# A change to a kernel

A Trainium2 kernel in raw Bass. Each change is traced through the code before it is run; then its result is given, and at the end why.

## The inputs

From the reference program:

~~~python
kernel_name = 'mk_conv_preact_d2_conv_nhwc256_r4_dc814e'
~~~

The reference program's inputs, by name, type and shape:

~~~text
x: float32 [32, 32, 32, 64]
L0_conv_q: float32 [2, 16]
L0_conv_Wk: float32 [64, 32]
L0_conv_Wv: float32 [64, 32]
L0_conv_Wmlp: float32 [32, 4]
L0_conv_alpha: float32 []
L0_conv_We: float32 [4, 3, 3, 64, 64]
L0_conv_be: float32 [4, 64]
L1_conv_t_in_w: float32 [256, 64]
L1_conv_t_conv_w: float32 [128, 4]
L1_conv_t_conv_b: float32 [128]
L1_conv_t_xproj_w: float32 [36, 128]
L1_conv_t_dt_w: float32 [128, 4]
L1_conv_t_dt_b: float32 [128]
L1_conv_t_A_log: float32 [128, 16]
L1_conv_t_D: float32 [128]
L1_conv_t_out_w: float32 [64, 128]
L1_conv_d_in_w: float32 [256, 64]
L1_conv_d_conv_w: float32 [128, 4]
L1_conv_d_conv_b: float32 [128]
L1_conv_d_xproj_w: float32 [36, 128]
L1_conv_d_dt_w: float32 [128, 4]
L1_conv_d_dt_b: float32 [128]
L1_conv_d_A_log: float32 [128, 16]
L1_conv_d_D: float32 [128]
L1_conv_d_out_w: float32 [64, 128]
~~~

## The kernel

This version passes the check below. Parts that the changes do not touch are left out, as marked.

~~~python
from contextlib import ExitStack
import concourse.bass as bass
from concourse import mybir
IMAGES, SIDE, CH = 32, 32, 64
HEADS, DIM_HEAD, EXPERTS, STEPS = 2, 16, 4, 3
PIX = SIDE * SIDE // 2
ROWS2 = SIDE // 2
INNER, STATES, TAPS = 128, 16, 4
SEQS = PIX // SIDE
UNITS = IMAGES * 4
MAIN, ANTI = 3 * 128, 4 * 64
PHASES = 2 * STEPS
PAD = TAPS - 1
WIDE = SIDE + PAD
def build(nc, x_in, wk, q, wvT, wmlp, alpha, we, be, mamba_w, out, mid_x, mid_n):
# ... lines 16 to 19 left out
    def sb(name, shape, dt=f32):
        return ctx.enter_context(nc.sbuf_tensor(name, shape, dt))
    def sem(name):
        return ctx.enter_context(nc.semaphore(name))
    with ctx:
# ... lines 25 to 29 left out
        route = sb("route", [128, 2, 32])
# ... lines 31 to 38 left out
        gain = sb("gain", [128, 4])
# ... lines 40 to 56 left out
        wo = [sb(f"wo{m}", [128, CH]) for m in range(2)]
        two = range(2)
        early = dict(
            norm_in=[sb(f"norm_in{h}", [128, SEQS * WIDE]) for h in two],
            gate=[sb(f"gate{n}", [128, PIX]) for n in two],
            xconv=[sb(f"xconv{b}", [128, PIX]) for b in two],
            soft=sb("soft", [128, PIX]), relu=sb("relu", [128, PIX]),
            dt=[sb(f"dt{b}", [128, SEQS, SIDE]) for b in two],
            dtx=[sb(f"dtx{b}", [128, PIX]) for b in two],
            bc_rows=[sb(f"bc_rows{b}", [2 * STATES, PIX]) for b in two])
# ... lines 67 to 80 left out
        first_loads = [(wk_sb[:], wk), (q_sb[:], q.partition_broadcast(128)), (wv_sb[:], wvT), (wmlp_sb[:], wmlp),
                       (gain[:, 0:1], alpha.partition_broadcast(128))]
        BOTH, ONE = MAIN + 128, MAIN + 192
        expert_loads = [(be_sb[:], be), (we_sb[:, :, 0:MAIN], we[:, :, 0:MAIN])]
        for rows, moves in ((slice(0, 64), ((MAIN, 192), (MAIN + 64, MAIN), (ONE, BOTH))),
                            (slice(64, 128), ((MAIN, MAIN), (MAIN + 64, 128), (BOTH, BOTH)))):
            for to, source in moves:
                expert_loads.append((we_sb[rows, :, to:to + 64], we[rows, :, source:source + 64]))
        mamba_loads = []
        for m in range(2):
            w = mamba_w[m]
            halves = (wi_rows, wi_rows) if m == 0 else wi_cols
            mamba_loads += [(wc[m][:], w["conv"]), (wd[m][:], w["d"]),
                            (halves[0][0:CH, :], w["in"]), (halves[1][CH:128, :], w["in"]),
# ... lines 95 to 97 left out
        norm_rows = nc.dram_tensor("norm_rows", (IMAGES, 128, ROWS2 * WIDE), f32, kind="Internal").ap()
        with ExitStack() as memory:
            s1 = stage1(nc, ctx, memory, x_in, mid_x, norm_rows, dict(
                neg_swap=neg_swap, both_par=both_par, pick=pick, spread=spread, route=route, ones=ones,
                group_mean=group_mean, tie=tie, gain=gain, we=we_sb, be=be_sb,
# ... lines 103 to 112 left out
        def tap_diags(m):
            for k in range(TAPS):
                dg = nc.vector.tensor_scalar(tap_diag[m][:, k, :], ident[:], wc[m][:, k:k + 1], None, ALU.mult)
            dg.then_inc(diag_ready, 1)
        def prepare_vector(dve, part):
# ... lines 118 to 120 left out
            elif part == 1:
                tap_diags(1)
                for m in range(2):
                    nc.vector.tensor_scalar(d_diag[m][:], ident[:], wd[m][:], None, ALU.mult)
            elif part == 2:
                dve.wait_ge(taps_spread, 1)
                for pair in range(2):
                    for half in range(2):
                        rows, k = slice(CH * half, CH * half + CH), TAPS - 1 - 2 * pair - half
                        nc.vector.tensor_tensor(w_rows[rows, pair, :], wi_rows[rows, 0:INNER],
                                                p_conv[2][rows, INNER * k:INNER * k + INNER], ALU.mult)
            else:
                dve.wait_ge(taps_spread, 2)
                for n, half, k in ((0, 0, 3), (1, 0, 1), (1, 1, 2), (2, 1, 0), (3, 1, 3), (3, 0, 2), (4, 1, 1), (4, 0, 0)):
                    rows = slice(CH * half, CH * half + CH)
                    nc.vector.tensor_tensor(w_cols[rows, n, :], wi_cols[half][rows, 0:INNER],
                                            p_conv[3][rows, INNER * k:INNER * k + INNER], ALU.mult)
                dve.wait_ge(wdt_products, 2)
                dve.wait_ge(a_exp, 2)
                for m in range(2):
                    nc.vector.tensor_copy(wdt[m][:], p_conv[m][:, 0:128])
                    last = nc.vector.tensor_scalar(wa[m][:], wa[m][:], -1.0, None, ALU.mult)
# ... lines 143 to 154 left out
        def prepare_scalar(act):
            act.wait_ge(mamba_loaded, MAMBA)
            for m in range(2):
                nc.scalar.activation(wa[m][:], wa[m][:], ACT.Exp).then_inc(a_exp, 1)
# ... lines 159 to 196 left out
        def _(dve):
# ... lines 198 to 204 left out
            nc.vector.memset(route[:], 0.0).then_inc(dve_chain, 1)
# ... lines 206 to 208 left out
            nc.vector.memset(wi_cols[0][CH:128, :], 0.0)
            nc.vector.memset(wi_cols[1][0:CH, :], 0.0)
# ... lines 211 to 217 left out
            nc.vector.tensor_tensor(wk_sb[:], wk_sb[:], q_sb[:], ALU.mult).then_inc(dve_chain, 1)
# ... lines 219 to 221 left out
            for par in range(2):
                rows = slice(64 * par, 64 * par + 64)
                for n in range(HEADS):
                    at = 8 * par + 4 * n
                    nc.vector.tensor_scalar(route[rows, 0, at:at + EXPERTS], ones[rows, 0:EXPERTS],
                                            kq[rows, n:n + 1], DIM_HEAD ** -0.5, ALU.mult, ALU.mult)
            dve.wait_ge(small_products, 2)
            for par in range(2):
                rows = slice(64 * par, 64 * par + 64)
                for n in range(HEADS):
                    at = 8 * par + 4 * n
                    copied = nc.vector.tensor_copy(route[rows, 1, at:at + EXPERTS], p_conv[n][rows, 0:EXPERTS])
            copied.then_inc(route_ready, 1)
            nc.vector.tensor_scalar(gain[:, 2:3], gain[:, 0:1], 0.0, None, ALU.max).then_inc(dve_chain, 1)
            dve.wait_ge(dve_chain, 9)
            dve.wait_ge(gain_act, 3)
            nc.vector.tensor_tensor(gain[:, 3:4], gain[:, 1:2], gain[:, 2:3], ALU.add).then_inc(dve_chain, 1)
# ... lines 239 to 244 left out
        def _(act):
# ... lines 246 to 251 left out
            nc.scalar.activation(gain[:, 1:2], gain[:, 0:1], ACT.Abs).then_inc(gain_act, 1)
            act.wait_ge(gain_act, 1)
            nc.scalar.activation(gain[:, 1:2], gain[:, 1:2], ACT.Exp, scale=-1.0).then_inc(gain_act, 1)
            act.wait_ge(gain_act, 2)
            nc.scalar.activation(gain[:, 1:2], gain[:, 1:2], ACT.Ln, bias=1.0).then_inc(gain_act, 1)
# ... lines 257 to 283 left out
def stage1(nc, ctx, memory, x_in, mid_x, norm_rows, c):
# ... lines 285 to 287 left out
    TEAM = 4
    BODIES = IMAGES // (2 * TEAM)
    R = 128
    ZEROS, ZEROS_DVE = 2 * TEAM * 3, 4 * TEAM
    def sb(name, shape, dt=f32):
        return memory.enter_context(nc.sbuf_tensor(name, shape, dt))
    def sem(name):
        return ctx.enter_context(nc.semaphore(name))
    team, two = range(TEAM), range(2)
    fresh = [[sb(f"fresh_{g}{a}", [128, PIX]) for a in team] for g in two]
    xc, padded, w_mixed, x1, xn = [], [], [], [], []
    for g in two:
        xc.append([sb(f"xc_{g}{a}", [128, PIX]) for a in team])
        padded.append([sb(f"pad_{g}{a}", [128, ROWS2, SIDE + 2]) for a in team])
        w_mixed.append([sb(f"wm_{g}{a}", [128, MAIN + ANTI]) for a in team])
        if g == 0:
            mix0 = [sb(f"mix0_{b}", [128, MAIN + ANTI]) for b in two]
            map_all = sb("map_all", [128, TEAM, PIX])
            attn = sb("attn", [R, PIX])
            scrap = sb("scrap", [R, PIX])
            mod_w = sb("mod_w", [R, 128])
            map_rows = sb("map_rows", [2 * TEAM, PIX])
    above_rows = [sb(f"above_{a}", [128, ROWS2, SIDE + 2]) for a in team]
    below_rows = [sb(f"below_{a}", [128, ROWS2, SIDE + 2]) for a in team]
    for g in two:
        x1.append([sb(f"x1_{g}{a}", [128, PIX]) for a in team])
        xn.append([sb(f"xn_{g}{a}", [128, ROWS2, WIDE]) for a in team])
    map_scratch = nc.dram_tensor("map_scratch", (2 * TEAM, PIX), f32, kind="Internal").ap()
    stats = sb("stats", [128, TEAM, 6])
    moments = sb("moments", [128, TEAM, 2])
    gn = sb("gn", [128, 10, TEAM])
# ... lines 319 to 323 left out
    kmap = sb("kmap", [R, 1])
    ratio = sb("ratio", [R, 1])
    ratios = sb("ratios", [R, TEAM * EXPERTS])
    logit = sb("logit", [128, TEAM, EXPERTS])
    prob = sb("prob", [128, TEAM, EXPERTS])
    col = sb("col", [128, 6, TEAM])
    above = sb("above", [128, TEAM, EXPERTS, EXPERTS])
    equal = sb("equal", [128, TEAM, EXPERTS, EXPERTS])
    rank = sb("rank", [128, TEAM, EXPERTS])
    chosen = sb("chosen", [128, TEAM, EXPERTS])
    wsel = sb("wsel", [128, TEAM, EXPERTS])
    bias_e = sb("bias_e", [128, TEAM, EXPERTS])
    bias = [sb(f"bias_{g}", [128, TEAM]) for g in two]
    allowed = [sb(f"allowed_{g}", [128, TEAM, EXPERTS]) for g in two]
    penalty = [sb(f"penalty_{g}", [128, TEAM, EXPERTS]) for g in two]
    p_route = memory.enter_context(nc.psum_tensor("p_route", [128, 512], f32))
    p_conv = [memory.enter_context(nc.psum_tensor(f"p_conv{a}", [128, 512], f32)) for a in team]
    p_modul = memory.enter_context(nc.psum_tensor("p_modul", [128, 512], f32))
    p_value = memory.enter_context(nc.psum_tensor("p_value", [128, 512], f32))
    p_small = memory.enter_context(nc.psum_tensor("p_small", [128, 512], f32))
    P_SWAP, P_SUM, P_LOGIT = slice(0, 1), slice(8, 10), slice(16, 16 + TEAM * EXPERTS)
    P_MEAN, P_VAR = slice(0, TEAM), slice(16, 16 + TEAM)
    fresh_in = [sem(f"s1_fresh{g}") for g in two]
    x_loaded = [sem(f"s1_x_loaded{g}") for g in two]
    stored = [sem(f"s1_stored{g}") for g in two]
    gn_mean_in = sem("s1_gn_mean_in")
    gn_mean = sem("s1_gn_mean")
    gn_var_in = sem("s1_gn_var_in")
    gn_var = sem("s1_gn_var")
    gn_v = sem("s1_gn_v")
    gn_ln = sem("s1_gn_ln")
    gn_rs = sem("s1_gn_rs")
    gn_scale = sem("s1_gn_scale")
    x_norm = sem("s1_x_norm")
    x_out = sem("s1_x_out")
# ... lines 359 to 364 stand in the diff
    exp_done = sem("s1_exp_done")
    parts_ready = sem("s1_parts_ready")
    sum_done = sem("s1_sum_done")
    ratios_ready = sem("s1_ratios_ready")
    logit_done = sem("s1_logit_done")
    mod_w_ready = sem("s1_mod_w_ready")
# ... lines 371 to 377 stand in the diff
    scaled = sem("s1_scaled")
    mix_ready = sem("s1_mix_ready")
    w_ready = sem("s1_w_ready")
    padded_ready = sem("s1_padded_ready")
    shifted_ready = sem("s1_shifted_ready")
    conv_done = sem("s1_conv_done")
    zeroed = sem("s1_zeroed")
    zeroed_dve = sem("s1_zeroed_dve")
    link = sem("s1_link")
    route = c["route"]
    def ge(eng, s, value):
        if value > 0:
            eng.wait_ge(s, value)
    def each_phase(eng, slot):
        for i in range(BODIES):
            for k in range(PHASES):
                slot(i, k, i > 0 or k == PHASES - 1, i < BODIES - 1 or k < PHASES - 1)
    def norm_in_phase(i, k, before, after):
        if k == PHASES - 1:
            return (4 * i + 2, "in", 0) if after else None
        if k == 0:
            return (4 * i - 1 if before else 1, "in", 1)
        if k in (1, 2) and before:
            return (4 * i - 1 + k, "out", k - 1)
        return None
    def conv_taken(eng, i, k, a):
        if k < PHASES - 2:
            ge(eng, x_step, 16 * i + (4 * k + a + 1))
        else:
            ge(eng, x1_ready, 8 * i + (4 * (k - PHASES + 2) + a + 1))
    def fetch_fresh(sp, body, g):
        for a in team:
            sp.dma_start(fresh[g][a][:], x_in[2 * TEAM * body + TEAM * g + a]).then_inc(fresh_in[g], 16)
    def fetch_first(sp):
        for g in two:
            fetch_fresh(sp, 0, g)
    def store_x(sp, g, body=BODIES - 1):
        sp.wait_ge(x1_ready, 8 * body + 4 * g + 4)
        for a in team:
            sp.dma_start(mid_x[2 * TEAM * body + TEAM * g + a], x1[g][a][:]).then_inc(stored[g], 16)
    def store_norm(sp, g, body=BODIES - 1):
        sp.wait_ge(x_out, 2 * body + g + 1)
        for a in team:
            sp.dma_start(norm_rows[2 * TEAM * body + TEAM * g + a],
                         xn[g][a][:].rearrange("p j w -> p (j w)")).then_inc(stored[g], 16)
    def sync_program(sp):
        def fetch(body, g):
            for a in team:
# ... lines 426 to 438 stand in the diff
                sp.wait_ge(x_norm, 2 * i + k + 1)
                fetch_fresh(sp, i + 1, k)
            if k in (2, 3) and i:
                store_x(sp, k - 2, i - 1)
                store_norm(sp, k - 2, i - 1)
                sp.wait_ge(stored[k - 2], 32 * TEAM * i)
                fetch(i, k - 2)
        for g in two:
            fetch(0, g)
        each_phase(sp, slot)
    def p_gn(n):
        return p_small if n >= 4 * BODIES - 2 else p_modul
    def group_mean(pe, n, maps=0):
        pe.wait_ge(gn_mean_in, n + 1)
        ge(pe, map_ready, maps)
        nc.tensor.matmul(p_gn(n)[:, P_MEAN], c["group_mean"][:], moments[:, :, 0],
                         start=True, stop=True).then_inc(gn_mean, 1)
    def group_var(pe, n):
        pe.wait_ge(gn_var_in, n + 1)
        nc.tensor.matmul(p_gn(n)[:, P_VAR], c["group_mean"][:], gn[:, 2, :],
                         start=True, stop=True).then_inc(gn_var, 1)
    def conv_main(pe, i, k, a):
        g, P = k % 2, i * PHASES + k
# ... lines 462 to 475 left out
    def conv_anti(pe, i, k, a):
        g, P = k % 2, i * PHASES + k
        bank = p_conv[a]
        pe.wait_ge(shifted_ready, 4 * P + a + 1)
        for n, dx in enumerate((0, 2)):
            at = MAIN + 128 * n
            nc.tensor.matmul(bank[0:64, :], w_mixed[g][a][:, at:at + 64], above_rows[a][:, :, dx:dx + SIDE],
                             start=False, stop=(n == 1))
            mm = nc.tensor.matmul(bank[64:128, :], w_mixed[g][a][:, at + 64:at + 128], below_rows[a][:, :, dx:dx + SIDE],
                                  start=False, stop=(n == 1))
        mm.then_inc(conv_done, 1)
    def last_conv(pe, a):
        conv_main(pe, BODIES - 1, PHASES - 1, a)
        if a == 2:
            group_mean(pe, 4 * BODIES - 2)
        conv_anti(pe, BODIES - 1, PHASES - 1, a)
        if a == 2:
            group_var(pe, 4 * BODIES - 2)
    def last_norm(pe):
        group_mean(pe, 4 * BODIES - 1)
        group_var(pe, 4 * BODIES - 1)
    def tensor_program(pe, prepare):
        def scores(i, k):
            g, t = k % 2, k // 2
            P = i * PHASES + k
            ge(pe, parts_ready, P)
            if t == 0:
                pe.wait_ge(x_norm, 2 * i + g + 1)
# ... lines 504 to 513 stand in the diff
        def total(P):
            pe.wait_ge(parts_ready, P + 1)
            nc.tensor.matmul(p_small[:, P_SUM], c["both_par"][:], parts[:], start=True, stop=True).then_inc(sum_done, 1)
        def logits(P):
            pe.wait_ge(ratios_ready, P + 1)
            nc.tensor.matmul(p_small[:, P_LOGIT], c["ones"][:], ratios[:], start=True, stop=True).then_inc(logit_done, 1)
        def modulation(P):
            pe.wait_ge(mod_w_ready, P + 1)
            ge(pe, map_ready, P)
            nc.tensor.matmul(p_modul[:], mod_w[:], attn[:], start=True, stop=True).then_inc(modul_done, 1)
        def slot(i, k, before, after):
            norm = norm_in_phase(i, k, before, after)
            P = i * PHASES + k
            last = (i, k - 1) if k else (i - 1, PHASES - 1)
            runs_conv = k > 0 or before
            if runs_conv:
                conv_main(pe, *last, 0)
            scores(i, k)
            if runs_conv:
                conv_anti(pe, *last, 0)
            swap(P)
            if norm:
                group_mean(pe, norm[0], P)
# ... lines 537 to 561 left out
    def group_root(act, n):
# ... lines 563 to 565 left out
        nc.scalar.activation(gn[:, 5, :], gn[:, 4, :], ACT.Exp, scale=-0.5).then_inc(gn_rs, 1)
    def norm_apply(act, n, kind, pair):
        act.wait_ge(gn_scale, n + 1)
        for a in team:
            src, dst = ((fresh[pair][a][:], xc[pair][a][:]) if kind == "in" else
                        (x1[pair][a][:].rearrange("p (j w) -> p j w", w=SIDE), xn[pair][a][:, :, PAD:]))
            o = nc.scalar.activation(dst, src, ACT.Identity, scale=gn[:, 9, a:a + 1], bias=gn[:, 7, a:a + 1])
        o.then_inc(x_norm if kind == "in" else x_out, 1)
    def shift(act, P, g, a, pieces):
        if pieces[0] == 0:
            ge(act, conv_done, 4 * (P - 1) + a + 1)
# ... lines 577 to 591 left out
    def last_apply(act, g):
        norm_apply(act, 4 * BODIES - 2 + g, "out", g)
    def scalar_program(act, prepare):
        def step_out(i, k, a):
            g = k % 2
            act.wait_ge(conv_done, 4 * (i * PHASES + k) + a + 1)
            nc.scalar.activation(xc[g][a][:], p_conv[a][:], ACT.Identity,
                                 bias=bias[g][:, a:a + 1]).then_inc(x_step, 1)
        def scale_experts(P, a):
            ge(act, w_ready, 4 * P + a - 1)
            b = a % 2
            nc.scalar.mul(mix0[b][:], c["we"][:, 0, :], wsel[:, a, 0:1]).then_inc(scaled, 1)
        def slot(i, k, before, after):
            P, g = i * PHASES + k, k % 2
            norm = norm_in_phase(i, k, before, after)
            steps = 1 <= k <= PHASES - 2
            act.wait_ge(neg_top_ready, P + 1)
            ge(act, modul_done, P)
            nc.scalar.activation(attn[:], p_route[:], ACT.Exp, bias=neg_top[:],
                                 accum_out=parts[:, 1:2]).then_inc(exp_done, 1)
            if P:
                shift(act, P - 1, 1 - g, 1, (1, 2, 3))
            if steps:
# ... lines 615 to 631 stand in the diff
            if P:
                shift(act, P - 1, 1 - g, 3, (2, 3))
            act.wait_ge(wsel_ready, P + 1)
            scale_experts(P, 0)
            scale_experts(P, 1)
            if norm:
                norm_apply(act, *norm)
            if steps:
                step_out(i, k - 1, 2)
            scale_experts(P, 2)
            scale_experts(P, 3)
            if steps:
                step_out(i, k - 1, 3)
            shift(act, P, g, 0, range(4))
            shift(act, P, g, 1, (0,) if after else range(4))
        group_root(act, 0)
        norm_apply(act, 0, "in", 0)
        act.wait_ge(zeroed, ZEROS)
        each_phase(act, slot)
    def gpsimd_program(pool):
        for g in two:
            for a in team:
                nc.gpsimd.memset(padded[g][a][:, :, 0:1], 0.0).then_inc(zeroed, 1)
                nc.gpsimd.memset(padded[g][a][:, :, SIDE + 1:], 0.0).then_inc(zeroed, 1)
# ... lines 656 to 663 stand in the diff
                                        xc[g][a][:].rearrange("p (j w) -> p j w", j=ROWS2),
                                        ALU.mult).then_inc(padded_ready, 1)
        each_phase(pool, slot)
    n_links = [0]
    def chain(dve, ins):
        n_links[0] += 1
        ins.then_inc(link, 1)
        dve.wait_ge(link, n_links[0])
    def norm_moments(dve, src):
        for a in team:
            st = nc.vector.bn_stats(stats[:, a, :], src[a][:])
        chain(dve, st)
        nc.vector.memset(hold[:], 0.0)
        for a in team:
            ag = nc.vector.bn_aggr(moments[:, a, :], stats[:, a, :])
        ag.then_inc(gn_mean_in, 1)
    def norm_variance_in(dve, n, free=None):
        dve.wait_ge(gn_mean, n + 1)
        if free:
            ge(dve, *free)
        chain(dve, nc.vector.tensor_copy(gn[:, 0, :], p_gn(n)[:, P_MEAN]))
        chain(dve, nc.vector.tensor_tensor(gn[:, 1, :], moments[:, :, 0], gn[:, 0, :], ALU.subtract))
        chain(dve, nc.vector.tensor_tensor(gn[:, 2, :], gn[:, 1, :], gn[:, 1, :], ALU.mult))
        nc.vector.tensor_tensor(gn[:, 2, :], gn[:, 2, :], moments[:, :, 1], ALU.add).then_inc(gn_var_in, 1)
    def norm_variance(dve, n):
        dve.wait_ge(gn_var, n + 1)
        nc.vector.tensor_scalar(gn[:, 3, :], p_gn(n)[:, P_VAR], 1e-5, None, ALU.add).then_inc(gn_v, 1)
    def norm_scale(dve, n):
        dve.wait_ge(gn_rs, n + 1)
        for src_r, dst_r in ((5, 8), (8, 9)):
            chain(dve, nc.vector.tensor_tensor(gn[:, 6, :], gn[:, src_r, :], gn[:, src_r, :], ALU.mult))
            chain(dve, nc.vector.tensor_tensor(gn[:, 6, :], gn[:, 6, :], gn[:, 3, :], ALU.mult))
            chain(dve, nc.vector.tensor_scalar(gn[:, 6, :], gn[:, 6, :], -0.5, 1.5, ALU.mult, ALU.add))
            chain(dve, nc.vector.tensor_tensor(gn[:, dst_r, :], gn[:, 6, :], gn[:, src_r, :], ALU.mult))
        nc.vector.scalar_tensor_tensor(gn[:, 7, :], gn[:, 0, :], -1.0, gn[:, 9, :],
                                       ALU.mult, ALU.mult).then_inc(gn_scale, 1)
    def step_last(dve, i, g, some):
        k = 2 * (STEPS - 1) + g
        dve.wait_ge(x_loaded[g], 16 * TEAM * i + 16 * TEAM)
        for a in some:
            dve.wait_ge(conv_done, 4 * (i * PHASES + k) + a + 1)
            nc.vector.scalar_tensor_tensor(x1[g][a][:], p_conv[a][:], bias[g][:, a:a + 1], x1[g][a][:],
                                           ALU.add, ALU.add).then_inc(x1_ready, 1)
    def x1_complete(dve, i, g):
        dve.wait_ge(x1_ready, 8 * i + 4 * g + 4)
    def mix_first(dve, P, g, a):
        dve.wait_ge(scaled, 4 * P + a + 1)
# ... lines 711 to 721 stand in the diff
    def norm_first(dve):
        dve.wait_ge(fresh_in[0], 16 * TEAM)
        norm_moments(dve, fresh[0])
        norm_variance_in(dve, 0)
        norm_variance(dve, 0)
        norm_scale(dve, 0)
        for a in team:
            nc.vector.memset(above_rows[a][:, 0, :], 0.0).then_inc(zeroed_dve, 1)
            nc.vector.memset(above_rows[a][0:64, 1:, SIDE + 1:], 0.0).then_inc(zeroed_dve, 1)
            nc.vector.memset(below_rows[a][:, ROWS2 - 1, :], 0.0).then_inc(zeroed_dve, 1)
            nc.vector.memset(below_rows[a][64:128, :ROWS2 - 1, SIDE + 1:], 0.0).then_inc(zeroed_dve, 1)
    def last_vector(dve, part):
        last, n = (BODIES - 1, 1), 4 * BODIES - 1
        if part == 0:
            norm_moments(dve, x1[0])
            norm_variance_in(dve, n - 1, (x_out, 2 * BODIES - 2))
            norm_variance(dve, n - 1)
            norm_scale(dve, n - 1)
            step_last(dve, *last, (2, 3))
            x1_complete(dve, *last)
            norm_moments(dve, x1[1])
        elif part == 1:
# ... lines 744 to 748 left out
    def vector_program(dve, prepare):
        def slot(i, k, before, after):
            g, t = k % 2, k // 2
            P = i * PHASES + k
            runs_conv = k > 0 or before
            def late(stage, *images):
                if runs_conv:
                    for a in images:
                        stage(dve, P - 1, 1 - g, a)
            norm = norm_in_phase(i, k, before, after)
            if norm:
                number, kind, pair = norm
                body = i + 1 if k == PHASES - 1 else i
                src = fresh[pair] if kind == "in" else x1[pair]
                free = {5: (x_out, 2 * i), 0: (x_norm, 2 * i + 1), 1: (x_norm, 2 * i + 2), 2: (x_out, 2 * i - 1)}[k]
            if k == PHASES - 1:
                ending = (i, 0)
            elif k == 0 and before:
                ending = (i - 1, 1)
            else:
                ending = None
            if t == 0:
                nc.vector.memset(allowed[g][:], 1.0)
                chain(dve, nc.vector.memset(penalty[g][:], 0.0))
            if norm:
# ... lines 774 to 780 stand in the diff
                prepare(dve, 0)
            dve.wait_ge(swap_done, P + 1)
            dve.wait_ge(top_ready, P + 1)
            nc.vector.scalar_tensor_tensor(neg_top[:], top[:], -1.0, p_small[:, P_SWAP],
                                           ALU.mult, ALU.min).then_inc(neg_top_ready, 1)
            if 1 <= k <= 2 * (STEPS - 1):
                chain(dve, nc.vector.scalar_tensor_tensor(allowed[1 - g][:, :, 0:3], rank[:, :, 0:3], 0.5,
                                                     allowed[1 - g][:, :, 0:3], ALU.is_gt, ALU.mult))
                chain(dve, nc.vector.tensor_scalar(penalty[1 - g][:], allowed[1 - g][:], -1.0, 1e9, ALU.add, ALU.mult))
            if norm:
                norm_variance_in(dve, number, free)
# ... lines 792 to 797 stand in the diff
            late(mix_second, 2, 3)
            if P == 0:
# ... lines 800 to 814 stand in the diff
            chain(dve, nc.vector.tensor_tensor(logit[:], logit[:], penalty[g][:], ALU.add))
            chain(dve, nc.vector.reduce_max(col[:, 0, :], logit[:], X))
# ... lines 817 to 822 stand in the diff
            chain(dve, nc.vector.tensor_tensor(prob[:], prob[:], per_image(2), ALU.mult))
            w_e = prob[:].unsqueeze(3).broadcast_to([128, TEAM, EXPERTS, EXPERTS])
            w_j = prob[:].unsqueeze(2).broadcast_to([128, TEAM, EXPERTS, EXPERTS])
            nc.vector.tensor_tensor(above[:], w_j, w_e, ALU.is_gt)
            chain(dve, nc.vector.tensor_tensor(equal[:], w_j, w_e, ALU.is_equal))
            chain(dve, nc.vector.tensor_tensor(equal[:], equal[:],
                                          c["tie"][:].unsqueeze(1).broadcast_to([128, TEAM, EXPERTS, EXPERTS]), ALU.mult))
            chain(dve, nc.vector.tensor_tensor(above[:], above[:], equal[:], ALU.add))
            chain(dve, nc.vector.reduce_sum(rank[:], above[:], X))
            chain(dve, nc.vector.scalar_tensor_tensor(chosen[:], rank[:], 1.5, prob[:], ALU.is_lt, ALU.mult))
            chain(dve, nc.vector.reduce_sum(col[:, 3, :], chosen[:], X))
            chain(dve, nc.vector.tensor_scalar(col[:, 4, :], col[:, 3, :], 1e-9, None, ALU.add))
            chain(dve, nc.vector.reciprocal(col[:, 5, :], col[:, 4, :]))
            ge(dve, w_ready, 4 * P)
            nc.vector.tensor_tensor(wsel[:], chosen[:], per_image(5), ALU.mult).then_inc(wsel_ready, 1)
            dve.wait_ge(wsel_ready, P + 1)
            chain(dve, nc.vector.tensor_tensor(bias_e[:], wsel[:],
                                          c["be"][:].unsqueeze(1).broadcast_to([128, TEAM, EXPERTS]), ALU.mult))
            if ending:
                step_last(dve, *ending, (0, 1))
            chain(dve, nc.vector.reduce_sum(bias[g][:], bias_e[:], X))
            if norm:
# ... lines 845 to 852 stand in the diff
                step_last(dve, *ending, (3,))
                x1_complete(dve, *ending)
        dve.wait_ge(*c["experts_loaded"])
        each_phase(dve, slot)
        for stage in (mix_first, mix_second, mix_last):
            for a in (2, 3):
                stage(dve, PHASES * BODIES - 1, 1, a)
        step_last(dve, BODIES - 1, 1, (0, 1))
    return dict(
        fetch_first=fetch_first, store_x=store_x, store_norm=store_norm, sync=sync_program,
        tensor=tensor_program, last_conv=last_conv, last_norm=last_norm,
        scalar=scalar_program, last_shifts=last_shifts, last_root=last_root, last_apply=last_apply,
        gpsimd=gpsimd_program, norm_first=norm_first, vector=vector_program, last_vector=last_vector,
        p_conv=p_conv, x_norm=x_norm, conv_done=conv_done, w_ready=w_ready, padded_ready=padded_ready,
        map_ready=map_ready, map_stored=map_stored, exp_done=exp_done, parts_ready=parts_ready,
        modul_done=modul_done, x1_ready=x1_ready, stored=stored, gn_v=gn_v)
def stage2(nc, ctx, memory, mid_x, norm_rows, out, c, early, s1):
    f32, bf16 = mybir.dt.float32, mybir.dt.bfloat16
    ACT, ALU = mybir.ActivationFunctionType, mybir.AluOpType
    ident, wi_rows, wi_cols, w_rows, w_cols, d_diag, wcb, wbc, wdt, wdtb, wa, wo = (
        c[k] for k in ("ident", "wi_rows", "wi_cols", "w_rows", "w_cols", "d_diag", "wcb", "wbc", "wdt", "wdtb", "wa", "wo"))
    N = STATES
    HALF = SIDE // 2
# ... lines 876 to 890 left out
    def sb(name, shape, dt=f32):
        return memory.enter_context(nc.sbuf_tensor(name, shape, dt))
    def ps(name):
        return memory.enter_context(nc.psum_tensor(name, [128, 512], f32))
    def sem(name):
        return ctx.enter_context(nc.semaphore(name))
    two, four = range(2), range(4)
# ... lines 898 to 900 left out
    bc_all = [sb(f"bc_all{k}", [128, CHUNK, 2, PIX]) for k in range(FREE_EARLY)]
    pool_drive = [sb(f"pool_drive{b}", [128, 2, PIX]) for b in two]
    decays = sb("decays", [128, DEEP, PIX])
    bc_all += [sb(f"bc_all{k}", [128, CHUNK, 2, PIX]) for k in range(FREE_EARLY, CHUNKS - 1)]
    state = sb("state", [128, DEEP, PIX])
    read = sb("read", [128, DEEP, PIX])
    bc_all.append(sb(f"bc_all{CHUNKS - 1}", [128, CHUNK, 2, PIX]))
    gate = early["gate"] + [sb(f"gate{n}", [128, PIX]) for n in (2, 3)]
    rows_out = sb("rows_out", [128, SIDE, ROWS2])
    gated = [sb(f"gated{b}", [128, PIX]) for b in two]
    cols_in = sb("cols_in", [128, SIDE, ROWS2 + 2])
    resid = sb("resid", [128, PIX])
    result = sb("result", [128, ROWS2, SIDE])
    bc_scratch = [nc.dram_tensor(f"bc_scratch{b}", (STATES, 2, PIX), f32, kind="Internal").ap() for b in two]
# ... lines 915 to 920 left out
    norm_loaded = [sem(f"norm_loaded{h}") for h in two]
# ... lines 922 to 952 left out
    def ge(eng, s, value):
        if value > 0:
            eng.wait_ge(s, value)
# ... lines 956 to 976 left out
    def store_rows(sp, u):
        b = u % 2
        sp.wait_ge(rows_copied, u + 1)
        for j in two:
            sp.dma_start(bc_scratch[b][:, j, :], bc_rows[b][STATES * j:STATES * j + STATES, :]).then_inc(rows_stored, 16)
        sp.wait_ge(rows_stored, 32 * u + 32)
    def spread_chunk(sp, u, k):
        ge(sp, read_done, PAIRS * u + k + 1 - PAIRS)
        part = bc_scratch[u % 2][CHUNK * k:CHUNK * k + CHUNK].rearrange("s j n -> (s j n)")
        sp.dma_start(bc_all[k][:].rearrange("p s j n -> p (s j n)"),
                     part.partition_broadcast(128)).then_inc(bc_loaded[k], 16)
# ... lines 988 to 999 left out
    def fetch_norm(sp, image, before):
        for h in two:
            ge(sp, z_done, before + h)
            rows = norm_rows[image, CH * h:CH * h + CH, :]
            sp.dma_start(norm_in[h][0:CH, :], rows).then_inc(norm_loaded[h], 16)
            sp.dma_start(norm_in[h][CH:128, 1:], rows[:, 0:SEQS * WIDE - 1]).then_inc(norm_loaded[h], 16)
# ... lines 1006 to 1009 left out
    def sync_program(sp):
# ... lines 1011 to 1016 left out
        for u in range(1, UNITS):
# ... lines 1018 to 1021 left out
            if u == 1:
                for g in two:
# ... lines 1024 to 1038 left out
    def project_conv(pe, u, unit):
# ... lines 1040 to 1044 left out
        ge(pe, left, u - 2)
        ge(pe, rows_copied, u)
        if m == ROWS:
            for pair in two:
                mm = nc.tensor.matmul(p_a[:], w_rows[:, pair, :],
                                      rows_of(half)[:, :, PAD - 2 * pair:PAD - 2 * pair + SIDE],
                                      start=(pair == 0), stop=(pair == 1))
        else:
            for p, terms in ((0, ((0, 0), (1, 1), (2, 2))), (1, ((3, 0), (4, 1)))):
                for n, shift in terms:
                    mm = nc.tensor.matmul(p_a[:, 256 * p:256 * p + 256], w_cols[:, n, :],
                                          cols_in[:, HALF * half:HALF * half + HALF, 2 - shift:2 - shift + ROWS2],
                                          start=(shift == 0), stop=((n, shift) == terms[-1]))
        mm.then_inc(conv_done, 1)
    def project_z(pe, u, unit):
        m, half, _ = unit
        ge(pe, dt_ready, u)
        if m == ROWS:
            nc.tensor.matmul(p_b[:], wi_rows[0:CH, INNER:], rows_of(half)[0:CH, :, PAD:],
                             start=True, stop=True).then_inc(z_done, 1)
        else:
            for p in two:
                mm = nc.tensor.matmul(p_b[:, 256 * p:256 * p + 256], wi_cols[p][:, INNER:],
                                      cols_in[:, HALF * half:HALF * half + HALF, 2:], start=True, stop=True)
            mm.then_inc(z_done, 1)
# ... lines 1070 to 1084 left out
    def project_in(pe, h):
        if h == 0:
# ... lines 1087 to 1089 left out
            pe.wait_ge(s1["map_ready"], 24)
# ... lines 1091 to 1095 left out
    def tensor_program(pe):
        def add_skip(u, b, unit):
            ge(pe, gated_done, u)
# ... lines 1099 to 1102 left out
        def project_out(u, b, unit, rows_used):
# ... lines 1104 to 1106 left out
            if m == ROWS:
                mm = nc.tensor.matmul(p_a[CH * half:CH * half + CH, :], wo[0][:], gated[b][:],
                                      start=True, stop=True)
            else:
# ... lines 1111 to 1115 left out
                for p in two:
                    mm = nc.tensor.matmul(p_a[CH * p:CH * p + CH, 0:256], wo[1][:], by_parity[:, :, p],
                                          start=False, stop=True)
            mm.then_inc(proj_done, 1)
# ... lines 1120 to 1154 left out
    def silus(act, u, b, unit):
        m = unit[0]
        act.wait_ge(conv_done, u + 1)
        ge(act, skip_added, u - 1)
        ge(act, dtx_ready, u - 1)
        nc.scalar.activation(same_shape(xconv[b][:], m), in_order(p_a, m), ACT.Silu,
                             bias=wcb[m][:]).then_inc(xconv_ready, 1)
        act.wait_ge(z_done, u + 1)
        ge(act, gated_done, u - 3)
# ... lines 1164 to 1168 left out
    def copy_rows(act, u, b):
        ge(act, rows_stored, 32 * (u - 1))
        act.wait_ge(bc_done, u + 1)
        nc.scalar.copy(bc_rows[b][:], p_a[0:2 * STATES, :]).then_inc(rows_copied, 1)
    def copy_dt(act, u, b):
        act.wait_ge(dt_summed, u + 1)
        ge(act, decay_done, N * (u - 1))
        nc.scalar.copy(dt[b][:].rearrange("p q t -> p (q t)"), p_b[:]).then_inc(dt_ready, 1)
    def copy_dtx(act, u, b):
        act.wait_ge(dtx_ready, u + 1)
        ge(act, drive_done, len(BY_DVE) * u)
        nc.scalar.copy(p_dtx[:], dtx[b][:]).then_inc(dtx_copied, 1)
    def soft_step(act, u, m, k):
        if k == 0:
            act.wait_ge(dtraw_done, u + 1)
            ge(act, dt_summed, u)
            nc.scalar.activation(soft[:], p_b[:], ACT.Abs, bias=wdtb[m][:]).then_inc(soft_steps, 1)
            nc.scalar.activation(relu[:], p_b[:], ACT.Relu, bias=wdtb[m][:]).then_inc(relu_done, 1)
        elif k == 1:
            act.wait_ge(soft_steps, 3 * u + 1)
            nc.scalar.activation(soft[:], soft[:], ACT.Exp, scale=-1.0).then_inc(soft_steps, 1)
        else:
            act.wait_ge(soft_steps, 3 * u + 2)
            nc.scalar.activation(soft[:], soft[:], ACT.Ln, bias=1.0).then_inc(soft_steps, 1)
    def decay(act, u, b, m, s):
        if s == 0:
            act.wait_ge(dt_ready, u + 1)
        ge(act, scan_done, PAIRS * u + s // 2 + 1 - DEEP // 2)
        nc.scalar.activation(decays[:, s % DEEP, :].rearrange("p (q t) -> p q t", t=SIDE)[:, :, 1:],
                             dt[b][:, :, 1:], ACT.Exp, scale=wa[m][:, s:s + 1]).then_inc(decay_done, 1)
    def move_drive(act, u, s):
        n = BY_POOL.index(s)
        act.wait_ge(pool_drive_done, len(BY_POOL) * u + n + 1)
        ge(act, scan_done, PAIRS * u + s // 2 - 1)
# ... lines 1203 to 1217 left out
    def scalar_program(act, last_root, last_apply):
        def leave_rows(u, b, unit):
            _, half, image = unit
            rows = slice(CH * half, CH * half + CH)
# ... lines 1222 to 1224 left out
            ge(act, cols_ready, image)
            nc.scalar.copy(rows_out[rows, :, :].rearrange("p w j -> p j w"),
                           p_a[rows, :].rearrange("p (j w) -> p j w", w=SIDE)).then_inc(left, 1)
        def leave_cols(u, unit):
            _, half, image = unit
            act.wait_ge(proj_done, u + 1)
            ge(act, out_stored, 16 * image)
# ... lines 1232 to 1281 left out
    def gpsimd_program(pool):
        def read_states(u, b, s):
            pool.wait_ge(bc_loaded[s // CHUNK], 16 * u + 16)
            ge(pool, y_added, N * u + s + 2 - DEEP)
# ... lines 1286 to 1288 left out
            nc.gpsimd.tensor_tensor(read[:, s % DEEP:s % DEEP + 2, :], state[:, s % DEEP:s % DEEP + 2, :],
                                    bc_all[s // CHUNK][:, :, 1, :], ALU.mult).then_inc(read_done, 1)
        def make_dtx(u, b):
            pool.wait_ge(dt_ready, u + 1)
            ge(pool, dtx_copied, u - 1)
            nc.gpsimd.tensor_tensor(dtx[b][:], dt[b][:].rearrange("p q t -> p (q t)"), xconv[b][:],
                                    ALU.mult).then_inc(dtx_ready, 1)
        def make_drive(u, b, s):
# ... lines 1297 to 1300 left out
            ge(pool, drive_moved, len(BY_POOL) * (u - 1) + n + 1)
            nc.gpsimd.tensor_tensor(pool_drive[n][:], dtx[b][:].unsqueeze(1).broadcast_to([128, 2, PIX]),
                                    bc_all[s // CHUNK][:, :, 0, :], ALU.mult).then_inc(pool_drive_done, 1)
# ... lines 1304 to 1317 left out
    def zero_decays(dve):
        dve.wait_ge(s1["padded_ready"], 96)
        dve.wait_ge(s1["map_stored"], 16 * 24)
        dve.wait_ge(s1["modul_done"], 24)
        nc.vector.memset(decays[:].rearrange("p s (q t) -> p s q t", t=SIDE)[:, :, :, 0:1], 0.0).then_inc(decay_zeroed, 1)
    def vector_program(dve, last_norm):
        def make_drives(u, p):
# ... lines 1325 to 1327 left out
            ge(dve, scan_done, PAIRS * u + p - 1)
            nc.vector.tensor_tensor(p_drive[:, 2 * (p % 2):2 * (p % 2) + 2, :], bc_all[p][:, :, 0, :],
                                    p_dtx[:].unsqueeze(1).broadcast_to([128, 2, PIX]), ALU.mult).then_inc(drive_done, 1)
        def scan_pair(u, p):
# ... lines 1332 to 1336 left out
            ge(dve, read_done, PAIRS * u + p + 1 - DEEP // 2)
            at = 2 * p % DEEP
            nc.vector.tensor_tensor_scan(state[:, at:at + 2, :].rearrange("p s n -> p (s n)"),
                                         decays[:, at:at + 2, :].rearrange("p s n -> p (s n)"),
                                         p_drive[:, 2 * (p % 2):2 * (p % 2) + 2, :].rearrange("p s n -> p (s n)"), 0.0,
                                         ALU.mult, ALU.add).then_inc(scan_done, 1)
        def apply_gate(u, b, unit):
            dve.wait_ge(y_added, N * u + N)
            dve.wait_ge(gate_ready, u + 1)
            ge(dve, proj_done, u - 1)
            nc.vector.tensor_tensor(gated[b][:], gate[gate_of(unit)][:], p_y[:], ALU.mult).then_inc(gated_done, 1)
        def slot(u, b, before, unit, after, later):
            if u == 1:
                for g in two:
                    dve.wait_ge(s1["stored"][g], STORED)
                nc.vector.memset(cols_in[:, :, 0:2], 0.0).then_inc(padded, 1)
            for half in two:
# ... lines 1354 to 1376 left out
def kernel(**inputs):
# ... lines 1378 to 1384 left out
    def give(name, a):
        a = np.ascontiguousarray(a)
        arrays[name] = a
        return nc.dram_tensor(name, a.shape, f32, kind="ExternalInput").ap()
# ... lines 1389 to 1427 left out
~~~

## The check

Each version is built for the chip and then run in the instruction-level simulator with its race detector on. The run must end, and the outputs must be finite and agree with the reference within bounds. A version can fail by a data race, a semaphore race, a deadlock, NaN or inf, wrong values, a read of memory that it has not written, or a refusal by the build. The simulator fills memory that was never written with NaN and refuses most reads of bytes that still belong to an earlier tile.

## Change 1, to the kernel above

~~~diff
--- before.py
+++ after.py
@@ -359,6 +359,8 @@
     x_step = sem("s1_x_step")
     x1_ready = sem("s1_x1_ready")
     score_done = sem("s1_score_done")
+    ratio_ready = sem("s1_ratio_ready")
+    value_done = sem("s1_value_done")
     top_ready = sem("s1_top_ready")
     swap_done = sem("s1_swap_done")
     neg_top_ready = sem("s1_neg_top_ready")
@@ -371,7 +373,7 @@
     modul_done = sem("s1_modul_done")
     map_ready = sem("s1_map_ready")
     map_stored = sem("s1_map_stored")
-    map_loaded = sem("s1_map_loaded")
+    map_loaded = [sem(f"s1_map_loaded{a}") for a in team]
     wexp_in = sem("s1_wexp_in")
     wexp_done = sem("s1_wexp_done")
     wsel_ready = sem("s1_wsel_ready")
@@ -426,13 +428,15 @@
                 sp.dma_start(x1[g][a][:], x_in[2 * TEAM * body + TEAM * g + a]).then_inc(x_loaded[g], 16)
         def spread_map(P):
             sp.wait_ge(map_ready, P + 1)
+            for a in team:
+                ge(sp, map_loaded[a], 32 * P)
             sp.dma_start(map_scratch[:], map_rows[:]).then_inc(map_stored, 16)
             ge(sp, padded_ready, 4 * P)
             sp.wait_ge(map_stored, 16 * P + 16)
-            for h in two:
-                rows = map_scratch[TEAM * h:TEAM * h + TEAM].rearrange("a n -> (a n)")
-                sp.dma_start(map_all[CH * h:CH * h + CH, :, :].rearrange("p a n -> p (a n)"),
-                             rows.partition_broadcast(CH)).then_inc(map_loaded, 16)
+            for a in team:
+                for h in two:
+                    sp.dma_start(map_all[CH * h:CH * h + CH, a, :],
+                                 map_scratch[TEAM * h + a].partition_broadcast(CH)).then_inc(map_loaded[a], 16)
         def slot(i, k, before, after):
             spread_map(i * PHASES + k)
             if k in (0, 1) and after and i < BODIES - 1:
@@ -504,10 +508,11 @@
             for a in team:
                 if t:
                     pe.wait_ge(x_step, 16 * i + (4 * (k - 2) + a + 1))
-                nc.tensor.matmul(p_route[32 * a:32 * a + 32, :], route[:, 0, :], xc[g][a][:], start=True, stop=True)
+                nc.tensor.matmul(p_route[32 * a:32 * a + 32, :], route[:, 0, :], xc[g][a][:],
+                                 start=True, stop=True).then_inc(score_done, 1)
             for a in team:
-                mm = nc.tensor.matmul(p_value[32 * a:32 * a + 32, :], route[:, 1, :], xc[g][a][:], start=True, stop=True)
-            mm.then_inc(score_done, 1)
+                nc.tensor.matmul(p_value[32 * a:32 * a + 32, :], route[:, 1, :], xc[g][a][:],
+                                 start=True, stop=True).then_inc(value_done, 1)
         def swap(P):
             pe.wait_ge(top_ready, P + 1)
             nc.tensor.matmul(p_small[:, P_SWAP], c["neg_swap"][:], top[:], start=True, stop=True).then_inc(swap_done, 1)
@@ -615,17 +620,17 @@
                 step_out(i, k - 1, 0)
             if P:
                 shift(act, P - 1, 1 - g, 2, range(4))
+            act.wait_ge(wexp_in, P + 1)
+            nc.scalar.activation(prob[:], logit[:], ACT.Exp, scale=1.0 / 1.5).then_inc(wexp_done, 1)
+            act.wait_ge(modul_done, P + 1)
+            ge(act, map_stored, 16 * P)
+            nc.scalar.activation(map_rows[:], p_modul[0:2 * TEAM, :], ACT.Identity, bias=1.0).then_inc(map_ready, 1)
+            if steps:
+                step_out(i, k - 1, 1)
             if norm:
                 group_root(act, norm[0])
             if P:
                 shift(act, P - 1, 1 - g, 3, (0, 1))
-            act.wait_ge(wexp_in, P + 1)
-            nc.scalar.activation(prob[:], logit[:], ACT.Exp, scale=1.0 / 1.5).then_inc(wexp_done, 1)
-            if steps:
-                step_out(i, k - 1, 1)
-            act.wait_ge(modul_done, P + 1)
-            ge(act, map_stored, 16 * P)
-            nc.scalar.activation(map_rows[:], p_modul[0:2 * TEAM, :], ACT.Identity, bias=1.0).then_inc(map_ready, 1)
             if P == 0:
                 prepare(act)
                 act.wait_ge(*c["experts_loaded"])
@@ -656,8 +661,8 @@
                 nc.gpsimd.memset(xn[g][a][:, :, 0:PAD], 0.0).then_inc(zeroed, 1)
         def slot(i, k, before, after):
             P, g = i * PHASES + k, k % 2
-            pool.wait_ge(map_loaded, 32 * P + 32)
             for a in team:
+                pool.wait_ge(map_loaded[a], 32 * P + 32)
                 ge(pool, conv_done, 4 * (P - 2) + a + 1)
                 nc.gpsimd.tensor_tensor(padded[g][a][:, :, 1:SIDE + 1],
                                         map_all[:, a, :].rearrange("p (j w) -> p j w", j=ROWS2),
@@ -711,11 +716,11 @@
         nc.vector.scalar_tensor_tensor(mix0[a % 2][:], c["we"][:, 1, :], wsel[:, a, 1:2], mix0[a % 2][:],
                                        ALU.mult, ALU.add).then_inc(mix_ready, 1)
     def mix_second(dve, P, g, a):
-        dve.wait_ge(mix_ready, 8 * P + (1, 2, 5, 6)[a])
+        dve.wait_ge(mix_ready, 8 * P + (1, 3, 5, 6)[a])
         nc.vector.scalar_tensor_tensor(mix0[a % 2][:], c["we"][:, 2, :], wsel[:, a, 2:3], mix0[a % 2][:],
                                        ALU.mult, ALU.add).then_inc(mix_ready, 1)
     def mix_last(dve, P, g, a):
-        dve.wait_ge(mix_ready, 8 * P + (3, 4, 7, 8)[a])
+        dve.wait_ge(mix_ready, 8 * P + (2, 4, 7, 8)[a])
         ge(dve, conv_done, 4 * (P - 2) + a + 1)
         nc.vector.scalar_tensor_tensor(w_mixed[g][a][:], c["we"][:, 3, :],
                                        wsel[:, a, 3:4], mix0[a % 2][:], ALU.mult, ALU.add).then_inc(w_ready, 1)
@@ -774,7 +779,7 @@
                 if kind == "in":
                     dve.wait_ge(fresh_in[pair], 16 * TEAM * body + 16 * TEAM)
                 norm_moments(dve, src)
-            dve.wait_ge(score_done, P + 1)
+            dve.wait_ge(score_done, TEAM * P + TEAM)
             nc.vector.reduce_max(top[:], p_route[:], X).then_inc(top_ready, 1)
             late(mix_first, 2, 3)
             if P == 0:
@@ -792,6 +797,7 @@
             if P == 0:
                 prepare(dve, 1)
             dve.wait_ge(exp_done, P + 1)
+            dve.wait_ge(value_done, TEAM * P + TEAM)
             nc.vector.tensor_tensor_reduce(
                 out=scrap[:], in0=p_value[:], in1=attn[:], scale=1.0, scalar=0.0,
                 op0=ALU.mult, op1=ALU.add, accum_out=parts[:, 0:1]).then_inc(parts_ready, 1)
@@ -800,15 +806,15 @@
                 prepare(dve, 2)
             dve.wait_ge(sum_done, P + 1)
             chain(dve, nc.vector.reciprocal(r[:], p_small[:, P_SUM][:, 1:2]))
-            chain(dve, nc.vector.tensor_tensor(ratio[:], p_small[:, P_SUM][:, 0:1], r[:], ALU.mult))
+            nc.vector.tensor_tensor(ratio[:], p_small[:, P_SUM][:, 0:1], r[:], ALU.mult).then_inc(ratio_ready, 1)
+            chain(dve, nc.vector.tensor_scalar(kmap[:], r[:], float(PIX), c["gain"][:, 3:4], ALU.mult, ALU.mult))
+            dve.wait_ge(ratio_ready, P + 1)
             nc.vector.tensor_scalar(ratios[:], c["pick"][:].rearrange("p a e -> p (a e)"), ratio[:], None, ALU.mult).then_inc(ratios_ready, 1)
             if norm:
                 norm_variance(dve, number)
-            late(mix_last, 2)
-            chain(dve, nc.vector.tensor_scalar(kmap[:], r[:], float(PIX), c["gain"][:, 3:4], ALU.mult, ALU.mult))
             ge(dve, modul_done, P)
             nc.vector.tensor_scalar(mod_w[:], c["spread"][:], kmap[:], None, ALU.mult).then_inc(mod_w_ready, 1)
-            late(mix_last, 3)
+            late(mix_last, 2)
             dve.wait_ge(logit_done, P + 1)
             chain(dve, nc.vector.tensor_tensor(logit[:], p_small[:, P_LOGIT].rearrange("p (a e) -> p a e", e=EXPERTS),
                                           allowed[g][:], ALU.mult))
@@ -817,6 +823,7 @@
             def per_image(j):
                 return col[:, j, :].unsqueeze(2).broadcast_to([128, TEAM, EXPERTS])
             nc.vector.tensor_tensor(logit[:], logit[:], per_image(0), ALU.subtract).then_inc(wexp_in, 1)
+            late(mix_last, 3)
             dve.wait_ge(wexp_done, P + 1)
             chain(dve, nc.vector.reduce_sum(col[:, 1, :], prob[:], X))
             chain(dve, nc.vector.reciprocal(col[:, 2, :], col[:, 1, :]))
@@ -845,8 +852,8 @@
                 norm_scale(dve, number)
             if P == 0:
                 prepare(dve, 3)
-            for stage in (mix_first, mix_second, mix_last):
-                for a in (0, 1):
+            for a in (0, 1):
+                for stage in (mix_first, mix_second, mix_last):
                     stage(dve, P, g, a)
             if ending:
                 step_last(dve, *ending, (2,))
~~~

### Trace

1. The hunks, in order.
 - New semaphores `ratio_ready` and `value_done`.
 - `map_loaded` becomes four semaphores.
 - `spread_map` waits on all four before it writes `map_scratch`, and spreads `map_all` with eight DMAs of [64, 512] in place of two.
 - `scores` increments `score_done` and `value_done` once per image.
 - ScalarE: the `prob` exponent, the `map_rows` write and `step_out(…, 1)` move ahead of `group_root` and `shift(…, 3, (0, 1))`.
 - GpSimd waits per image on `map_loaded[a]`.
 - `mix_second` and `mix_last` get new constants.
 - VectorE waits for `TEAM * P + TEAM`, and `value_done` is added before the read of `p_value`.
 - `kmap` moves up, and both late `mix_last` calls move down.
 - The end of the slot runs images 0 and 1 stage by stage.

2. Map DMAs. The old halves held rows `TEAM * h` to `TEAM * h + TEAM` flattened, so image a sat at row `TEAM * h + a`. The new source `map_scratch[TEAM * h + a].partition_broadcast(CH)` is [64, 512] and matches `map_all[CH * h:CH * h + CH, a, :]`. Together the eight DMAs cover every byte that Pool reads.

3. Map counts. Each `map_loaded[a]` gains 2 × 16 = 32 per phase. Pool waits for 32 at P=0, 416 at P=12 and 768 at P=23. The Trainium skill's DMA page warns that partial counts of two DMAs sharing a semaphore prove nothing, but each wait here asks for the full sum of everything issued. Could phase P+1's DMAs fill the count early? They are issued after `ge(sp, padded_ready, 4 * P)` for their own P, hence after Pool's last wait of the earlier phase. The new wait `ge(sp, map_loaded[a], 32 * P)` orders the write of `map_scratch` after the earlier reads, and names only DMAs already issued, so it cannot block on itself.

4. Scores. Four increments per phase give 4, 52 and 96 at P=0, 12 and 23, equal to `TEAM * P + TEAM`. `reduce_max` then reads a finished `p_route`. Does it collide with the value matmuls still running? Those write `p_value`, another 2 KiB bank (512 fp32). `p_value` is read only after `dve.wait_ge(value_done, TEAM * P + TEAM)`. For reuse, `ge(pe, parts_ready, P)` follows the previous `tensor_tensor_reduce`, which followed `exp_done`, so both banks are free by then.

5. Mix counts. In phase P, image 0 takes `mix_ready` to 8P+1 (first) and 8P+2 (second), and image 1 to 8P+3 and 8P+4. The late calls run first on 2 and 3 (8P+5, 8P+6), then second on 2 and 3 (8P+7, 8P+8). The new tables (1, 3, 5, 6) and (2, 4, 7, 8) name exactly the producer of each read. The tail after `each_phase` runs the stages over (2, 3) in that late order, so 5 to 8 hold there as well.

6. Can the per-image order block against ScalarE? `scale_experts(P, 1)` needs `w_ready` 4P, complete once the late `mix_last` of image 3 has run earlier in slot P. `mix_first` for image 1 then sees `scaled` 4P+2. `scale_experts(P, 2)` waits for 4P+1, given by `mix_last` of image 0, and image 3 waits for 4P+2. `mix0[0]` is thus overwritten only after image 0 has read it, and `mix0[1]` likewise for image 1.

7. The ratio hunk. `r` is chained, `ratio` increments `ratio_ready`, and `kmap` reads only `r` and `gain`. `dve.wait_ge(ratio_ready, P + 1)` stands before `ratios` reads `ratio`. `kmap` is chained before `mod_w` reads it. PE writes the logits into `p_small` only after `ratios_ready`, when both reads of `P_SUM` are done, so that bank has no new overlap. The wait that follows the write of `gain[:, 3:4]` lies in lines left out; `kmap` moves only past the `ratios`, variance and mix instructions of the same slot.

8. `p_modul`. `norm_variance` reads `P_VAR` there, and modulation overwrites the bank after `mod_w_ready`. `norm_variance` still precedes `mod_w` on VectorE, a strict FIFO by the Trainium skill's PSUM page. On ScalarE, `map_rows` still waits for `modul_done` P+1 and `map_stored` 16P, and the next `group_mean` waits on `map_ready` P.

9. Does the ScalarE move create a cycle? ScalarE now waits for `modul_done` P+1 before the first half of shift 3. If PE ran `conv_anti` of image 3 before modulation, both would stop. In the passing order, pieces (2, 3) of that shift already came after the `modul_done` wait, so `conv_anti(3)`, which needs the finished shift, must follow modulation. `wexp_in` depends on `logit_done` and, in norm phases, on `gn_var`; neither needs `group_root`. `gn_rs` is awaited only in `norm_scale`, after `wsel`. `step_out` keeps the order 0, 1, 2, 3, so the `x_step` counts hold.

10. Does moving the late `mix_last` calls create one? Image 2 now follows `mod_w_ready` and precedes the `logit_done` wait; modulation is only signalled sooner, and its `modul_done` P wait concerns the earlier phase. Image 3 now follows the `logit_done` wait. A cycle would need PE to run the main convolution of image 3 ahead of `logits(P)`. That order stands in lines 537 to 561, left out. If the convolution instead comes between logits and modulation, the chain `logit_done`, `wexp_in`, `mix_last(3)`, `w_ready`, convolution, modulation proceeds, because `mix_last(3)` stands before the `wexp_done` wait. No printed line shows the blocking order.

11. Reuse of memory. `zero_decays` waits for `padded_ready` 96, `map_stored` 384 and `modul_done` 24. The last Pool product follows all `map_loaded` DMAs, so `map_all` is idle when stage 2 takes the space. The exported dictionary holds neither `map_loaded` nor `score_done`. SBUF does not grow, and five more semaphores are a small addition.

12. Weighing. Every changed count agrees with its producers, and each moved read keeps a wait. The riskiest access is the late `mix_last(3)` behind `logit_done`, whose PE partner is unseen; the printed waits close its data ordering through `mix_ready` 8 and `conv_done`. The riskiest new data path is the per-image `map_all` load, closed by `pool.wait_ge(map_loaded[a], 32 * P + 32)`. The forecast is a pass, with a deadlock from the unseen PE order as the remaining risk.

Verdict before the run: it passes the check (chance of passing: 83 in 100).

### Result

The version passed the check.

## Why change 1 passed

A near version failed with a data race:

~~~text
RaceCondition: Single-core race (core 0)
WRITE(map_scratch) without proper synchronization with prior op READ(map_scratch) that updates s1_map_loaded3 to 16, but this WRITE only waited on s1_map_loaded3 >= 0. Both are SDMA packets (numbered per (queue, engine) ring, over the whole run, in the order their producers registered them): prior is packets on HWDGE queue of SP (qSPDynamicHW) engines 0,1,2,3,4,5,6,7,8,9,10,11,12,13,14,15 (#45 on engine 0); current is packets on HWDGE queue of SP (qSPDynamicHW) engines 0,1,2,3,4,5,6,7 (#51 on engine 0): the two DMAs spray these bytes over their engines differently (or the simulator does not kn [cut]
[cut]
~~~

From that version to this one:

~~~diff
--- before.py
+++ after.py
@@ -429,4 +429,6 @@
         def spread_map(P):
             sp.wait_ge(map_ready, P + 1)
+            for a in team:
+                ge(sp, map_loaded[a], 32 * P)
             sp.dma_start(map_scratch[:], map_rows[:]).then_inc(map_stored, 16)
             ge(sp, padded_ready, 4 * P)
~~~

The place most easily broken is the reuse of `map_scratch`. Phase P writes it while the spreading DMAs of phase P-1 may still be reading it. `ge(sp, map_loaded[a], 32 * P)` for every image keeps it right: each image gets two DMAs of 16 per phase, so 32 * P means all of them have landed.

The near version lacked exactly these two lines. Its message names a WRITE of `map_scratch` against a prior READ that raises `s1_map_loaded3` to 16, with a wait of only >= 0. That READ is the first of image 3's two DMAs. Both sides are on SP's queue. Within one ring of it a later write comes after an earlier read, but the message shows the READ on engines 0 to 15 and the WRITE on engines 0 to 7, spread differently over these bytes. The Trainium skill's DMA page says that nothing orders DMAs across the engines and that the completion semaphore must be waited on.

The change removed indirect protection. Before it, Pool waited once for the whole map, so any `padded_ready` implied that every read had ended. Pool now waits per image. `map_ready` now comes before `shift(act, P - 1, 1 - g, 3, (0, 1))` and after the shifts of images 0 to 2, which likely explains why image 3 is named; the lines of `shift` after its `conv_done` wait are left out. `ge(sp, padded_ready, 4 * P)` stands after the write and cannot help.

On a chip. No chip run of this version is shown, and a pass in the simulator leaves that open.

The trace in hindsight. Step 1 misnames its last hunk: the old loop ran images 0 and 1 stage by stage, and the new one takes each image through its three stages in turn, as steps 5 and 6 rightly count. Step 3 decided it: it quotes the new wait, counts 32 per image and phase, and says that the wait "orders the write of `map_scratch` after the earlier reads". It does not see that the per-image Pool wait and the earlier `map_ready` made the wait necessary, and step 12 ranks `mix_last(3)` and the `map_all` load above it.

Step 10 rests on the left-out PE order and step 7 on a left-out wait for `gain`; step 9 infers part of PE's order from the passing kernel. The pass settles all three for the simulator: no deadlock and no race occurred.

To carry over. When one semaphore for a whole buffer is split per image and a consumer's signal moves earlier, check whether the next write of the DRAM scratch still follows every earlier DMA read, since the same DMA queue does not order them across its engines.
